# A change to a kernel

A Trainium2 kernel in Tile for eight cores. Each change is traced through the code before it is run; then its result is given, and at the end why.

## The inputs

From the reference program:

~~~python
kernel_name = 'mk_macaron_d1_jaxref_r8_d07b52'
~~~

The reference program's inputs, by name, type and shape, before any split over the cores:

~~~text
L0_attn_x: bfloat16 [4, 1024, 128]
L0_attn_w_qkv: bfloat16 [128, 384]
L0_attn_w_proj: bfloat16 [128, 128]
L0_ffn_router_w: bfloat16 [128, 14]
L0_ffn_rms_w: bfloat16 [14, 128]
L0_ffn_w1: bfloat16 [14, 128, 256]
L0_ffn_w2: bfloat16 [14, 256, 128]
L0_ffn_rms_w_s: bfloat16 [2, 128]
L0_ffn_w1_s: bfloat16 [2, 128, 256]
L0_ffn_w2_s: bfloat16 [2, 256, 128]
~~~

## The kernel

This version passes the check below.

~~~python
import math
import ml_dtypes
import numpy as np
import concourse.bass as bass
from concourse import mybir
from concourse.libnrt import PhysicalAddress, get_dma_mask_from_physical, logical_to_physical_core_id
F32 = mybir.dt.float32
BF16 = mybir.dt.bfloat16
U32 = mybir.dt.uint32
ACT = mybir.ActivationFunctionType
ALU = mybir.AluOpType
AX = mybir.AxisListType
EPS = 1e-5
RMS_EPS = 1.1920929e-07
GATE_EPS = 1e-9
NODE = 128
CHIP = 8
H, DH = 16, 8
FAR = -1024.0
EXP_RANGE = 82.0
SHIFT = -3.0
SCALE = DH ** -0.5
def input_shard_spec():
    return {"L0_attn_x": (("core_a", "core_b"), None, None)}
def _bf(a):
    return np.asarray(a, np.float32).astype(ml_dtypes.bfloat16)
def _split3(v):
    v = np.asarray(v, np.float64)
    hi = _bf(v).astype(np.float64)
    mid = _bf(v - hi).astype(np.float64)
    lo = _bf(v - hi - mid).astype(np.float64)
    return hi, mid, lo
def _tables():
    plain = np.array([2.0 ** (-0.5 * (i + 1)) for i in range(H)])
    hi, mid, lo = _split3(plain / SCALE)
    kc = np.zeros((2, 128, 8, 2, 64), np.float32)
    qc = np.zeros((2, 128, 512), np.float32)
    mk = np.zeros((2, 128, 64), np.float32)
    sc = np.zeros((128, 8), np.float32)
    tk = np.zeros((2, 1024), np.float32)
    tq = np.zeros((2, 128, 4), np.float32)
    u = np.arange(512)
    for par in range(2):
        tok_own = 2 * u + par
        tok_peer = 2 * u + 1 - par
        for r in range(4):
            for s, tok in enumerate((tok_own, tok_peer)):
                t2 = tok.reshape(8, 64)
                for j in range(3):
                    kc[par, 32 * r + 8 + j, :, s, :] = 8 * (t2 // 8)
                    kc[par, 32 * r + 11 + j, :, s, :] = t2 % 8
                for j in range(16):
                    kc[par, 32 * r + 16 + j, :, s, :] = (t2 % 128) // 8 == j
            qc[par, 32 * r + 14] = 8 * (tok_own // 8) + 4
            qc[par, 32 * r + 15] = 1
            for j in range(16):
                qc[par, 32 * r + 16 + j] = np.where(j > (tok_own % 128) // 8, FAR, 0.0)
        w = np.arange(64)
        ktok = np.concatenate([2 * w + par, 2 * w + 1 - par])
        qtok = 2 * w + par
        mk[par] = (ktok[:, None] <= qtok[None, :])
        tk[par] = np.stack([tok_own.reshape(8, 64), tok_peer.reshape(8, 64)], 1).reshape(-1)
        tq[par] = tok_own.reshape(4, 128).T
    for g in range(4):
        for r in range(4):
            h = 4 * g + r
            for j in range(2):
                sc[32 * r + 8 + 3 * j, g] = hi[h]
                sc[32 * r + 9 + 3 * j, g] = mid[h]
                sc[32 * r + 10 + 3 * j, g] = lo[h]
            sc[32 * r + 14, 4 + g] = -hi[h]
            sc[32 * r + 15, 4 + g] = SHIFT / SCALE
    kc = kc.reshape(2, 128, 1024)
    qc = qc[:, :, None, :] + sc[None, :, 0:4, None]
    lim = ((EXP_RANGE - 6.0 * plain) / (SCALE * 128 * 1.03)) ** 2
    gt = np.zeros((128, 130), np.float32)
    gt[:, 0:128] = np.kron(np.eye(16), np.ones((8, 8)))
    gt[:, 128] = np.repeat(lim ** 8, 8)
    gt[:, 129] = 1.0
    return kc, qc, mk, sc, tk, tq, gt, plain
def kernel(tc, ins, outs):
    nc = tc.nc
    x_in = ins["L0_attn_x"]
    out = outs[0]
    kc_np, qc_np, mk_np, sc_np, tk_np, tq_np, gt_np, slopes = _tables()
    kc_d = nc.inline_tensor(_bf(kc_np), name="kc_tab")
    qc_d = nc.inline_tensor(_bf(qc_np), name="qc_tab")
    mk_d = nc.inline_tensor(_bf(mk_np), name="mk_tab")
    idf_d = nc.inline_tensor(np.eye(128, dtype=np.float32), name="idf_tab")
    idb_d = nc.inline_tensor(_bf(np.eye(128)), name="idb_tab")
    sc_d = nc.inline_tensor(sc_np, name="sc_tab")
    tk_d = nc.inline_tensor(tk_np, name="tk_tab")
    tq_d = nc.inline_tensor(tq_np, name="tq_tab")
    gt_d = nc.inline_tensor(gt_np, name="gt_tab")
    misc_np = np.zeros((128, 24), np.float32)
    misc_np[:, 0:14] = np.arange(14)[None, :]
    misc_d = nc.inline_tensor(misc_np, name="misc_tab")
    parv = nc.vector.partition_id() % 2
    with (
        tc.sbuf_pool(name="const", bufs=1) as cp,
        tc.sbuf_pool(name="big", bufs=1) as bp,
        tc.sbuf_pool(name="work", bufs=2) as wp,
        tc.sbuf_pool(name="abuf", bufs=14) as ap_,
        tc.sbuf_pool(name="gbuf", bufs=4) as gp_,
        tc.sbuf_pool(name="pbuf", bufs=10) as pp_,
        tc.psum_pool(name="ps", bufs=1) as ps,
    ):
        class Bank:
            def __init__(self, tag, offset, bufs):
                self.kw = dict(tag=tag, offset=offset, bufs=bufs)
            def tile(self, shape, dtype, name):
                return ps.tile(shape, dtype, name=name, **self.kw)
        pz = Bank("z", 0, 2)
        pS = Bank("S", 0, 3)
        pSa = [Bank("S%d" % i, 4096 * i, 1) for i in range(3)]
        pye = Bank("ye", 8192, 2)
        pacc = Bank("acc", 12288, 1)
        pm = Bank("m", 14336, 1)
        xall = bp.tile([128, 4, 2, 128], BF16, name="xall")
        nc.sync.dma_start(xall[:], x_in[0].rearrange("(t p two) d -> p t two d", two=2, p=128))
        rms_b = cp.tile([16, 128], BF16, name="rms_b")
        nc.scalar.dma_start(rms_b[0:2, :], ins["L0_ffn_rms_w_s"][:])
        w1 = bp.tile([128, 16, 256], BF16, name="w1")
        w2 = bp.tile([128, 16, 2, 128], BF16, name="w2")
        nc.sync.dma_start(w1[:, 0:2], ins["L0_ffn_w1_s"][:].rearrange("e d f -> d e f"))
        nc.scalar.dma_start(rms_b[2:16, :], ins["L0_ffn_rms_w"][:])
        idb = cp.tile([128, 128], BF16, name="idb")
        nc.scalar.dma_start(idb[:], idb_d[:])
        nc.sync.dma_start(w1[:, 2:6], ins["L0_ffn_w1"][0:4].rearrange("e d f -> d e f"))
        idf = cp.tile([128, 128], F32, name="idf")
        nc.scalar.dma_start(idf[:], idf_d[:])
        rw_b = cp.tile([128, 14], BF16, name="rw_b")
        nc.scalar.dma_start(rw_b[:], ins["L0_ffn_router_w"][:])
        misc = cp.tile([128, 24], F32, name="misc")
        nc.scalar.dma_start(misc[:], misc_d[:])
        tl = cp.tile([128, 8], F32, name="tl")
        nc.vector.memset(tl[:], 0.0)
        nc.scalar.activation(tl[:], tl[:], ACT.Silu)
        warm = cp.tile([128, 512], BF16, name="warm")
        nc.vector.memset(warm[:], 0.0)
        half = cp.tile([128, 2], F32, name="half")
        nc.gpsimd.memset(half[:], -0.5)
        vaug = bp.tile([128, 8, 16, 32], BF16, name="vaug")
        nc.gpsimd.memset(vaug[:], 1.0)
        obuf = bp.tile([128, 4, 4, 2, 128], BF16, name="obuf")
        nc.vector.memset(obuf[:], 0.0)
        xt = bp.tile([128, 4, 128], BF16, name="xt")
        for a, b in ((4, 10), (10, 14)):
            nc.sync.dma_start(w1[:, 2 + a:2 + b], ins["L0_ffn_w1"][a:b].rearrange("e d f -> d e f"))
        nc.scalar.dma_start(w2[:, 0:2], ins["L0_ffn_w2_s"][:].rearrange("e (p c) d -> p e c d", c=2))
        for a, b in ((0, 4), (4, 10), (10, 14)):
            nc.sync.dma_start(w2[:, 2 + a:2 + b], ins["L0_ffn_w2"][a:b].rearrange("e (p c) d -> p e c d", c=2))
        par = nc.sync.partition_id() % 2
        wqkv = bp.tile([128, 3, 4, 4, 8], BF16, name="wqkv")
        nc.sync.dma_start(wqkv[:], ins["L0_attn_w_qkv"][:].rearrange("d (t g r k) -> d t g r k", t=3, g=4, r=4))
        qc = bp.tile([128, 4, 512], BF16, name="qc")
        nc.sync.dma_start(qc[:], qc_d[:][bass.ds(par, 1)].squeeze(0))
        kc = bp.tile([128, 2, 512], BF16, name="kc")
        nc.sync.dma_start(kc[:], kc_d[:].rearrange("two p (s n) -> two p s n", s=2)[bass.ds(par, 1)].squeeze(0))
        sc = cp.tile([128, 8], F32, name="sc")
        nc.sync.dma_start(sc[:], sc_d[:])
        gtab = cp.tile([128, 130], F32, name="gtab")
        nc.sync.dma_start(gtab[:], gt_d[:])
        mk = cp.tile([128, 64], BF16, name="mk")
        nc.sync.dma_start(mk[:], mk_d[:][bass.ds(par, 1)].squeeze(0))
        wpj = bp.tile([128, 128], BF16, name="wpj")
        nc.sync.dma_start(wpj[:], ins["L0_attn_w_proj"][:])
        def warmup(n):
            for _ in range(n):
                wz = pz.tile([128, 2, 512], F32, name="wz")
                nc.tensor.matmul(wz[:, 0], warm[:, 0:128], warm[:], start=True, stop=True)
        rmsT = cp.tile([128, 16], F32, name="rmsT")
        w1s = bp.tile([128, 16, 256], BF16, name="w1s")
        wqa = bp.tile([128, 2, 4, 4, 32], BF16, name="wqa")
        hown = bp.tile([128, 2, 256], BF16, name="hown")
        hpeer = bp.tile([128, 2, 256], BF16, name="hpeer")
        kaug = bp.tile([128, 4, 2, 512], BF16, name="kaug")
        qaug = bp.tile([128, 4, 512], BF16, name="qaug")
        x1 = bp.tile([128, 4, 128], F32, name="x1")
        x2 = bp.tile([128, 4, 128], F32, name="x2")
        def prep_w1(e, eng):
            eng.tensor_scalar(w1s[:, e], w1[:, e], rmsT[:, e:e + 1], None, ALU.mult)
        def ln_stats(src, n):
            mv = wp.tile([128, n, 2], F32, name="mv%d" % n)
            st = wp.tile([128, n, 6], F32, name="st%d" % n)
            for t in range(n):
                nc.vector.bn_stats(st[:, t], src[:, t])
            for t in range(n):
                nc.vector.bn_aggr(mv[:, t], st[:, t])
            return mv
        class Pre:
            pass
        def g_norm(p, src, n):
            mv = ln_stats(src, n)
            ab = wp.tile([128, 2, n], F32, name="ab%d" % n)
            nc.vector.tensor_scalar(ab[:, 1], mv[:, :, 1], 1.0 + RMS_EPS, RMS_EPS * EPS, ALU.mult, ALU.add)
            pw = wp.tile([128, 2, n], F32, name="pw%d" % n)
            nc.gpsimd.tensor_tensor(pw[:, 1], ab[:, 1], half[:, 0:n], ALU.pow)
            nc.vector.tensor_scalar(ab[:, 0], mv[:, :, 1], EPS, None, ALU.add)
            nc.gpsimd.tensor_tensor(pw[:, 0], ab[:, 0], half[:, 0:n], ALU.pow)
            yield
            xs = wp.tile([128, n, 128], F32, name="xs%d" % n)
            for t in range(n):
                nc.vector.tensor_scalar(xs[:, t], src[:, t], mv[:, t, 0:1], pw[:, 1, t:t + 1], ALU.subtract, ALU.mult)
            yield
            tp = pm.tile([128, n, 128], F32, name="tp%d" % n)
            for t in range(n):
                nc.tensor.transpose(tp[:, t], xs[:, t], idf[:])
            h16 = wp.tile([128, 128 * n], BF16, name="h16")
            p.h16 = h16[:]
            tpf = tp[:].rearrange("p t n -> p (t n)")
            nc.vector.tensor_copy(h16[:], tpf)
            p.lo = wp.tile([128, 128 * n], BF16, name="lo%d" % n)
            nc.vector.tensor_tensor(p.lo[:], tpf, h16[:], ALU.subtract)
            yield
            p.n = n
            p.hi = h16
            p.ir = wp.tile([128, n], F32, name="ir%d" % n)
            nc.vector.tensor_tensor(p.ir[:], pw[:, 0], ab[:, 1], ALU.mult)
            nc.vector.tensor_tensor(p.ir[:], p.ir[:], pw[:, 1], ALU.mult)
        def g_gates(p):
            n = p.n
            W = lambda shape, dt, name: wp.tile(shape, dt, name="%s_%d" % (name, n))
            lp = pm.tile([128, n, 14], F32, name="lp%d" % n)
            for t in range(n):
                nc.tensor.matmul(lp[:, t], p.hi[:, 128 * t:128 * t + 128], rw_b[:], start=True, stop=False)
                nc.tensor.matmul(lp[:, t], p.lo[:, 128 * t:128 * t + 128], rw_b[:], start=False, stop=True)
            lg = W([128, n, 14], F32, "lg")
            nc.vector.tensor_tensor(lg[:], lp[:], p.ir[:].unsqueeze(2).to_broadcast([128, n, 14]), ALU.mult)
            m8 = W([128, n, 8], F32, "m8")
            i8 = W([128, n, 8], U32, "i8")
            for t in range(n):
                nc.vector.max(m8[:, t], lg[:, t])
            ee = W([128, n, 2, 14], F32, "ee")
            d = W([128, n, 14], F32, "d")
            nc.vector.tensor_tensor(d[:], lg[:], m8[:, :, 0:1].to_broadcast([128, n, 14]), ALU.subtract)
            for t in range(n):
                nc.vector.max_index(i8[:, t], m8[:, t], lg[:, t])
            yield
            th = W([128, n, 14], F32, "th")
            nc.scalar.activation(th[:], d[:], ACT.Tanh, scale=0.5)
            idx = W([128, n, 2], F32, "idx")
            nc.vector.tensor_copy(idx[:], i8[:, :, 0:2])
            io = misc[:, 0:14].unsqueeze(1).to_broadcast([128, n, 14])
            o1 = W([128, n, 14], F32, "o1")
            o2 = W([128, n, 14], F32, "o2")
            nc.vector.tensor_tensor(o1[:], io, idx[:, :, 0:1].to_broadcast([128, n, 14]), ALU.is_equal)
            nc.vector.tensor_tensor(o2[:], io, idx[:, :, 1:2].to_broadcast([128, n, 14]), ALU.is_equal)
            yield
            nc.vector.tensor_scalar(th[:], th[:], -1.0, 1.0, ALU.mult, ALU.add)
            nc.vector.tensor_tensor(o1[:], o1[:], o2[:], ALU.add)
            rc = W([128, n, 14], F32, "rc")
            nc.vector.reciprocal(rc[:], th[:])
            nc.vector.tensor_scalar(ee[:, :, 0], rc[:], 2.0, -1.0, ALU.mult, ALU.add)
            nc.vector.tensor_tensor(ee[:, :, 1], ee[:, :, 0], o1[:], ALU.mult)
            yield
            sm = W([128, n, 2], F32, "sm")
            nc.vector.tensor_reduce(sm[:], ee[:], AX.X, ALU.add)
            dn = W([128, n], F32, "dn")
            nc.vector.scalar_tensor_tensor(dn[:], sm[:, :, 0], GATE_EPS, sm[:, :, 1], ALU.mult, ALU.add)
            nc.vector.reciprocal(dn[:], dn[:])
            p.gt = W([128, n, 16], F32, "gt")
            nc.vector.memset(p.gt[:, :, 0:2], 0.5)
            nc.vector.scalar_tensor_tensor(p.gt[:, :, 2:16], ee[:, :, 1], 0.5, dn[:].unsqueeze(2).to_broadcast([128, n, 14]), ALU.mult, ALU.mult)
        def run(*gens):
            for g in gens:
                for _ in g:
                    pass
        def u_z(k, h16):
            z = pz.tile([128, 2, 2, 256], F32, name="z")
            for e in range(2):
                for c in range(2):
                    nc.tensor.matmul(z[:, e, c], w1s[:, 2 * k + e, c::2], h16, start=True, stop=True)
            a = ap_.tile([128, 2, 2, 256], BF16, name="a")
            nc.scalar.activation(a[:], z[:], ACT.Silu)
            return a
        def u_ye(k, a):
            ye = pye.tile([128, 2, 2, 128], F32, name="ye")
            for t in range(2):
                for e in range(2):
                    for c in range(2):
                        nc.tensor.matmul(
                            ye[:, t, e], a[:, e, c, 128 * t:128 * t + 128], w2[:, 2 * k + e, c],
                            start=(t == 0 and e == 0 and c == 0), stop=(c == 1), skip_group_check=True,
                        )
            return ye
        class Ffn:
            def __init__(self, s, y, xin, dst, pooled):
                self.s, self.y, self.xin, self.dst, self.pooled = s, y, xin, dst, pooled
                self.late = []
                self.first = s == 0
                self.c = xin if not pooled else None
                self.acc = None
            def prod(self, k, ye, gt):
                gv = gt[:, :, 2 * k:2 * k + 2].unsqueeze(3).to_broadcast([128, 2, 2, 128])
                if k in self.pooled:
                    pr = gp_.tile([128, 2, 2, 128], F32, name="prf")
                    nc.vector.tensor_tensor(pr[:], ye[:], gv, ALU.mult)
                    if self.acc is None:
                        self.acc = pr
                    else:
                        nc.gpsimd.tensor_tensor(self.acc[:], self.acc[:], pr[:], ALU.add)
                    if k == self.pooled[-1]:
                        self.c = wp.tile([128, 2, 128], F32, name="cpool")
                        nc.gpsimd.tensor_tensor(self.c[:], self.acc[:, :, 0], self.xin, ALU.add)
                        nc.gpsimd.tensor_tensor(self.c[:], self.c[:], self.acc[:, :, 1], ALU.add)
                else:
                    pr = gp_.tile([128, 2, 2, 128], BF16, name="prb")
                    nc.vector.tensor_tensor(pr[:], ye[:], gv, ALU.mult)
                    self.late.append((k, pr))
            def accum(self):
                for k, pr in self.late:
                    for e in range(2):
                        nc.tensor.matmul(self.y, idb[:], pr[:, :, e], start=self.first, stop=True, skip_group_check=True)
                        self.first = False
                self.late = []
            def fold(self):
                self.accum()
                nc.vector.tensor_tensor(self.dst, self.y, self.c if not self.pooled else self.c[:], ALU.add)
        def g_attn_h(s):
            mv = ln_stats(x1[:, 2 * s:2 * s + 2], 2)
            va = wp.tile([128, 2], F32, name="va")
            nc.vector.tensor_scalar(va[:], mv[:, :, 1], EPS, None, ALU.add)
            rs = wp.tile([128, 2], F32, name="rs")
            nc.gpsimd.tensor_tensor(rs[:], va[:], half[:], ALU.pow)
            yield
            hn = wp.tile([128, 2, 128], BF16, name="hn")
            for t in range(2):
                nc.vector.tensor_scalar(hn[:, t], x1[:, 2 * s + t], mv[:, t, 0:1], rs[:, t:t + 1], ALU.subtract, ALU.mult)
            yield
            tp = pm.tile([128, 256], BF16, name="tpb")
            for t in range(2):
                nc.tensor.transpose(tp[:, 128 * t:128 * t + 128], hn[:, t], idb[:])
            nc.vector.tensor_copy(hown[:, s], tp[:])
        def phys(logical):
            return logical_to_physical_core_id(logical, 0, trn_type="TRN2")
        def engines(src, dst, n, skip=0):
            free = get_dma_mask_from_physical(src, dst)
            got = [e for e in range(16) if free >> e & 1][skip:skip + n]
            assert len(got) == n, (src, dst, free)
            return sum(1 << e for e in got)
        def send_peer(cc, s):
            for arm in tc.SwitchCoreId([mybir.EngineType.Pool], n=NODE):
                me = arm.pa.phys
                base = arm.logical - arm.logical % CHIP
                peer = phys(base + ((arm.logical % CHIP) ^ 1))
                pa = PhysicalAddress.from_phys(peer)
                cc.remote_dma(
                    hpeer[:, s], hown[:, s], remote_sem=cc.sems[s], pid=pa.pnc, routing_id=pa.rid,
                    dma_engine_mask=engines(me, peer, 8),
                )
            cc.wait_inc(cc.sems[s], 8, acquire=[hpeer[:, s]])
        def send_root(cc, sem, ts, fin):
            for arm in tc.SwitchCoreId([mybir.EngineType.Pool], n=NODE):
                me = arm.pa.phys
                rank = arm.logical % CHIP
                root = phys(arm.logical - rank)
                pa = PhysicalAddress.from_phys(root)
                ne = 8 // len(ts)
                for i, t in enumerate(ts):
                    cc.remote_dma(
                        obuf[:, t, rank // 2, rank % 2], fin[:, t % 2], remote_sem=sem, pid=pa.pnc, routing_id=pa.rid,
                        dma_engine_mask=engines(me, root, ne, ne * i),
                    )
                if rank == 0:
                    cc.wait_inc(sem, 64, acquire=[obuf[:, ts[0]:ts[-1] + 1]])
        def ho(s):
            return hown[:, s].rearrange("p (a n) -> p a n", a=4)
        def hp(s):
            return hpeer[:, s].rearrange("p (a n) -> p a n", a=4)
        def do_q(s, g):
            qp = pm.tile([128, 256], F32, name="qp")
            nc.tensor.matmul(qp[:], wqa[:, 0, g].rearrange("d r k -> d (r k)"), hown[:, s], start=True, stop=True)
            nc.vector.tensor_tensor(qaug[:, g, 256 * s:256 * s + 256], qp[:], qc[:, g, 256 * s:256 * s + 256], ALU.add)
        def put_k(kp, s, g, last):
            wk = wqa[:, 1, g].rearrange("d r k -> d (r k)")
            nc.tensor.matmul(kp[:, :, 0], wk, ho(s), start=True, stop=last, skip_group_check=True)
            nc.tensor.matmul(kp[:, :, 1], wk, hp(s), start=False, stop=last, skip_group_check=True)
        def do_k(s, g):
            kp = pm.tile([128, 4, 2, 64], F32, name="kp")
            put_k(kp[:], s, g, True)
            nc.vector.scalar_tensor_tensor(
                kaug[:, g, s], kp[:].rearrange("p a b n -> p (a b n)"), sc[:, 4 + g:5 + g], kc[:, s], ALU.add, ALU.add)
        def do_v(s):
            wv = wqkv[:, 2].rearrange("d g r k -> d (g r k)")
            vp = pm.tile([128, 4, 16, 8], F32, name="vp")
            for i, hx in enumerate((ho(s), hp(s))):
                for b in range(4):
                    nc.tensor.matmul(vp[64 * i:64 * i + 64, b].rearrange("p h k -> p (h k)"), hx[:, b], wv, start=True, stop=True, tile_position=(0, 64 * i))
            nc.vector.tensor_copy(vaug[:, 4 * s:4 * s + 4, :, 0:8].rearrange("p b h k -> p (b h) k"), vp[:].rearrange("p b h k -> p (b h) k"))
        def s_units(s, gs):
            b = 4 * s
            units = []
            for g in gs:
                if s:
                    units.append((512, [(g, 0, 0, 256, 0), (g, 1, 0, 256, 256)], False))
                    units.append((512, [(g, 2, 0, 256, 0), (g, 3, 0, 256, 256)], False))
                units.append((512, [
                    (g, b, 0, 64, 192), (g, b + 1, 64, 64, 128), (g, b + 2, 128, 64, 64), (g, b + 3, 192, 64, 0),
                    (g, b, 64, 192, 256), (g, b + 2, 192, 64, 448)], True))
            units.append((256, [(gs[0], b + 1, 128, 128, 0), (gs[1], b + 1, 128, 128, 128)], False))
            return units
        def pv_pieces(pieces, masked):
            if not masked:
                return pieces
            g, kb, q0, w, o = pieces[0]
            return [(g, kb, 0, 256, o)] + pieces[1:4] + pieces[5:]
        def attention(done):
            units = []
            for s in range(2):
                for gs in ((0, 1), (2, 3)):
                    us = s_units(s, gs)
                    for n, u in enumerate(us):
                        units.append((s, gs, n, len(us), u))
            accs = {}
            seen = set()
            pend = []
            def pv(item):
                s, gs, n, tot, (wid, pieces, masked), P = item
                if (s, gs[0]) not in accs:
                    pair = pacc.tile([128, 2, 256], F32, name="acc")
                    for n2, g in enumerate(gs):
                        accs[(s, g)] = pair[:, n2]
                for g, kb, q0, w, o in pv_pieces(pieces, masked):
                    for r in range(4):
                        nc.tensor.matmul(
                            accs[(s, g)][32 * r:32 * r + 32, q0:q0 + w], vaug[:, kb, 4 * g + r], P[r // 2][:, r % 2, o:o + w],
                            start=(s, gs, r) not in seen, stop=(n == tot - 1),
                            tile_position=(0, 32 * r), skip_group_check=True,
                        )
                        seen.add((s, gs, r))
                if n == tot - 1:
                    for g in gs:
                        ab = wp.tile([128, 256], BF16, name="accs%d" % g)
                        nc.vector.tensor_copy(ab[:], accs[(s, g)])
                        done[(s, g)] = ab
            for i, (s, gs, n, tot, u) in enumerate(units):
                wid, pieces, masked = u
                S = []
                for j in range(2):
                    S.append(pSa[j if i < 3 else (2 * i + j + 2) % 3].tile([128, 2, 512], F32, name="S"))
                for g, kb, q0, w, o in pieces:
                    for r in range(4):
                        nr = 32 if q0 + 256 * s == 64 * kb else 16
                        kr = kaug[32 * r:32 * r + nr, g, kb // 4, 128 * (kb % 4):128 * (kb % 4) + 128]
                        nc.tensor.matmul(
                            S[r // 2][:, r % 2, o:o + w], kr, qaug[32 * r:32 * r + nr, g, 256 * s + q0:256 * s + q0 + w],
                            start=True, stop=True, tile_position=(32 * r, 0),
                        )
                while len(pend) > (3 if i < 6 else 2 if i < 16 else 1):
                    pv(pend.pop(0))
                P = [pp_.tile([128, 2, 512], BF16, name="P") for _ in range(2)]
                for j in range(2):
                    nc.scalar.activation(P[j][:, :, 0:wid], S[j][:, :, 0:wid], ACT.Exp, scale=SCALE)
                    yield 2 * i + j
                    if masked:
                        v = P[j][:, :, 0:256].rearrange("p i (a n) -> p i a n", a=4)
                        eng = nc.gpsimd if j and s == 0 else nc.vector
                        eng.tensor_tensor(v, v, mk[:].unsqueeze(1).unsqueeze(1).to_broadcast([128, 2, 4, 64]), ALU.mult)
                pend.append((s, gs, n, tot, u, P))
            yield -2
            while pend:
                pv(pend.pop(0))
                yield -1
        def g_out(s, done):
            tp = pm.tile([128, 2, 16, 32], BF16, name="otp")
            for t in range(2):
                for g in range(4):
                    nc.tensor.transpose(tp[:, t, 4 * g:4 * g + 4].rearrange("p r k -> p (r k)"), done[(s, g)][:, 128 * t:128 * t + 128], idb[:])
            rec = wp.tile([128, 2, 16, 1], F32, name="rec")
            nc.vector.reciprocal(rec[:], tp[:, :, :, 8:9])
            o_ = wp.tile([128, 2, 16, 8], BF16, name="o_")
            nc.vector.tensor_tensor(o_[:], tp[:, :, :, 0:8], rec[:].to_broadcast([128, 2, 16, 8]), ALU.mult)
            os_ = [o_[:, 0], o_[:, 1]]
            yield
            tq = pm.tile([128, 2, 128], BF16, name="tq")
            for t in range(2):
                nc.tensor.transpose(tq[:, t], os_[t].rearrange("p h k -> p (h k)"), idb[:])
            oT = wp.tile([128, 2, 128], BF16, name="oT")
            nc.vector.tensor_copy(oT[:], tq[:])
            yield
            pp = pm.tile([128, 2, 128], F32, name="pp")
            for t in range(2):
                nc.tensor.matmul(pp[:, t], oT[:, t], wpj[:], start=True, stop=True)
            nc.vector.tensor_tensor(x2[:, 2 * s:2 * s + 2], pp[:], x1[:, 2 * s:2 * s + 2], ALU.add)
            yield
        flag = cp.tile([1, 1], mybir.dt.int32, name="flag")
        def g_guard():
            wq = wqkv[:, 0].rearrange("d g r k -> d (g r k)")
            wk = wqkv[:, 1].rearrange("d g r k -> d (g r k)")
            blk = gtab[:, 0:128]
            wv = wqkv[:, 2].rearrange("d g r k -> d (g r k)")
            pg = pm.tile([128, 3, 128], F32, name="pg")
            for j, w in enumerate((wq, wk, wv)):
                nc.tensor.matmul(pg[:, j], w, w, start=True, stop=True)
            gb = wp.tile([128, 3, 128], BF16, name="gb")
            nc.vector.tensor_tensor(gb[:], pg[:], blk.unsqueeze(1).to_broadcast([128, 3, 128]), ALU.mult)
            yield
            top = wp.tile([128, 1], F32, name="top")
            nc.vector.tensor_reduce(top[:], gb[:].rearrange("p a b -> p (a b)"), AX.X, ALU.max, apply_absolute_value=True)
            cur = None
            for lvl in range(3):
                pa = pm.tile([128, 2, 128], F32, name="pa")
                if lvl == 0:
                    nc.tensor.matmul(pa[:, 0], gb[:, 0], gb[:, 1], start=True, stop=True)
                    nc.tensor.matmul(pa[:, 1], gb[:, 1], gb[:, 0], start=True, stop=True)
                else:
                    nc.tensor.matmul(pa[:, 0], cur[:, 1], cur[:, 0], start=True, stop=True)
                    nc.tensor.matmul(pa[:, 1], cur[:, 0], cur[:, 1], start=True, stop=True)
                cur = wp.tile([128, 2, 128], BF16 if lvl < 2 else F32, name="gp%d" % lvl)
                nc.scalar.copy(cur[:], pa[:])
                yield
            pr = wp.tile([128, 128], F32, name="gpr")
            nc.vector.tensor_tensor(pr[:], cur[:, 0], cur[:, 1], ALU.mult)
            rs_ = wp.tile([128, 1], F32, name="grs")
            nc.vector.tensor_reduce(rs_[:], pr[:], AX.X, ALU.add)
            yield
            ph = pm.tile([128, 1], F32, name="ph")
            nc.tensor.matmul(ph[:], blk, rs_[:], start=True, stop=True)
            b1 = wp.tile([128, 1], F32, name="gb1")
            nc.vector.tensor_scalar(b1[:], ph[:], gtab[:, 128:129], None, ALU.is_gt)
            bad = wp.tile([128, 1], F32, name="gbad")
            nc.vector.scalar_tensor_tensor(bad[:], top[:], 16.0, b1[:], ALU.is_ge, ALU.add)
            yield
            pf = pm.tile([1, 1], F32, name="pf")
            nc.tensor.matmul(pf[:], bad[:], gtab[:, 129:130], start=True, stop=True)
            nc.vector.tensor_copy(flag[:], pf[:])
        def slow_attention():
            tkb = bp.tile([128, 1024], F32, name="tkb")
            nc.sync.dma_start(tkb[:], tk_d[:][bass.ds(par, 1)].squeeze(0).partition_broadcast(128))
            tqb = bp.tile([128, 4], F32, name="tqb")
            nc.sync.dma_start(tqb[:], tq_d[:][bass.ds(par, 1)].squeeze(0))
            far = bp.tile([128, 4, 1024], BF16, name="far")
            for t in range(4):
                nc.vector.tensor_scalar(far[:, t], tkb[:], tqb[:, t:t + 1], -1e30, ALU.is_gt, ALU.mult)
            for s in range(2):
                do_v(s)
            osl = bp.tile([128, 4, 16, 8], BF16, name="osl")
            for g in range(4):
                qf = bp.tile([128, 512], F32, name="qf")
                kf = bp.tile([128, 2, 512], F32, name="kf")
                for s in range(2):
                    qp = pm.tile([128, 256], F32, name="qp")
                    nc.tensor.matmul(qp[:], wqa[:, 0, g].rearrange("d r k -> d (r k)"), hown[:, s], start=True, stop=True)
                    nc.vector.tensor_copy(qf[:, 256 * s:256 * s + 256], qp[:])
                    kp = pm.tile([128, 4, 2, 64], F32, name="kp")
                    put_k(kp[:], s, g, True)
                    nc.vector.tensor_copy(kf[:, s], kp[:].rearrange("p a b n -> p (a b n)"))
                for r in range(4):
                    h = 4 * g + r
                    for t in range(4):
                        nk = 256 * (t + 1)
                        S = pS.tile([128, 2, 512], F32, name="S")
                        for c in range(0, nk, 512):
                            w = min(512, nk - c)
                            nc.tensor.matmul(
                                S[:, c // 512, 0:w], qf[32 * r:32 * r + 8, 128 * t:128 * t + 128], kf[32 * r:32 * r + 8, c // 512, 0:w],
                                start=True, stop=True, tile_position=(32 * r, 0))
                        fb = wp.tile([128, 1024], F32, name="fb")
                        nc.vector.scalar_tensor_tensor(fb[:, 0:nk], tkb[:, 0:nk], float(slopes[h]), far[:, t, 0:nk], ALU.mult, ALU.add)
                        nc.vector.scalar_tensor_tensor(
                            fb[:, 0:nk], S[:].rearrange("p a b -> p (a b)")[:, 0:nk], SCALE, fb[:, 0:nk], ALU.mult, ALU.add)
                        nm = wp.tile([128, 1], F32, name="nm")
                        nc.vector.tensor_reduce(nm[:], fb[:, 0:nk], AX.X, ALU.max, negate=True)
                        pf_ = wp.tile([128, 1024], BF16, name="pfb")
                        nc.scalar.activation(pf_[:, 0:nk], fb[:, 0:nk], ACT.Exp, bias=nm[:])
                        acc = pacc.tile([128, 32], F32, name="acc")
                        for kb in range(2 * t + 2):
                            pt = pm.tile([128, 128], BF16, name="pt")
                            nc.tensor.transpose(pt[:], pf_[:, 128 * kb:128 * kb + 128], idb[:])
                            pts = wp.tile([128, 128], BF16, name="pts")
                            nc.vector.tensor_copy(pts[:], pt[:])
                            nc.tensor.matmul(acc[:], pts[:], vaug[:, kb, h], start=(kb == 0), stop=(kb == 2 * t + 1))
                        rc_ = wp.tile([128, 1], F32, name="rcs")
                        nc.vector.reciprocal(rc_[:], acc[:, 8:9])
                        nc.vector.tensor_scalar(osl[:, t, h], acc[:, 0:8], rc_[:], None, ALU.mult)
            for t in range(4):
                tq_ = pm.tile([128, 128], BF16, name="tq")
                nc.tensor.transpose(tq_[:], osl[:, t].rearrange("p h k -> p (h k)"), idb[:])
                oT = wp.tile([128, 128], BF16, name="oTs")
                nc.vector.tensor_copy(oT[:], tq_[:])
                pp = pm.tile([128, 128], F32, name="pp")
                nc.tensor.matmul(pp[:], oT[:], wpj[:], start=True, stop=True)
                nc.vector.tensor_tensor(x2[:, t], pp[:], x1[:, t], ALU.add)
        def chain(*gens):
            for g in gens:
                yield from g
        ov = out[:].rearrange("b (t p q) d -> p t b (q d)", t=4, q=2)
        ENG = {mybir.EngineType.Activation, mybir.EngineType.PE, mybir.EngineType.DVE, mybir.EngineType.Pool}
        with tc.collective(
            replica_groups=[list(range(8))], shared_outs=[hpeer[:], obuf[:]], sems=5,
        ) as cc:
            P1 = Pre(), Pre()
            seq = [(s, k) for s in range(2) for k in range(8)]
            with tc.manual_schedule(engines=ENG):
                nc.vector.tensor_copy(xt[:], xall[:, :, bass.ds(parv, 1)].squeeze(2))
                warmup(8)
                rmp = pm.tile([128, 16], BF16, name="rmp")
                nc.tensor.transpose(rmp[:], rms_b[:], idb[0:16, 0:16])
                warmup(5)
                nc.scalar.copy(rmsT[:], rmp[:])
                for e in range(4):
                    nc.scalar.activation(w1s[:, e], w1[:, e], ACT.Copy, scale=rmsT[:, e:e + 1])
                a = []
                def z_next():
                    s, k = seq[len(a)]
                    a.append(u_z(k, P1[s].h16))
                nA, nB = (g_norm(P1[s], xt[:, 2 * s:2 * s + 2], 2) for s in range(2))
                gA, gB = (g_gates(P1[s]) for s in range(2))
                next(nA)
                warmup(2)
                next(nA)
                prep_w1(4, nc.vector)
                prep_w1(5, nc.vector)
                for e in range(10, 13):
                    prep_w1(e, nc.gpsimd)
                next(nA)
                z_next()
                run(nA)
                next(gA)
                z_next()
                prep_w1(6, nc.vector)
                prep_w1(7, nc.vector)
                next(gA)
                next(nB)
                for e in range(13, 16):
                    prep_w1(e, nc.gpsimd)
                nc.gpsimd.memset(wqa[:], 0.0)
                for t in range(2):
                    nc.gpsimd.tensor_copy(wqa[:, t, :, :, 0:8], wqkv[:, t])
                z_next()
                z_next()
                next(gA)
                prep_w1(8, nc.vector)
                prep_w1(9, nc.vector)
                run(gA)
                late_pre = chain(nB, gB)
                ye = {}
                yt = pacc.tile([128, 2, 2, 128], F32, name="y")
                F = [Ffn(s, yt[:, s], xt[:, 2 * s:2 * s + 2], x1[:, 2 * s:2 * s + 2], (1, 2, 3)) for s in range(2)]
                def do_ye(n):
                    ye[n] = u_ye(seq[n][1], a[n])
                LATE = (6, 7)
                upto = (6, 7, 8, 9, 10, 11, 11, 12, 13, 14, 15, 16)
                def step(n):
                    if n + 1 < 8 + LATE[0] and n + 1 not in ye:
                        do_ye(n + 1)
                    s, k = seq[n]
                    F[s].accum()
                    F[s].prod(k, ye[n], P1[s].gt)
                    while len(a) < (upto[n] if n < 12 else 16):
                        z_next()
                        if len(a) == 16:
                            nc.scalar.activation(tl[:], a[15][:, 0, 0, 0:8], ACT.Exp)
                    next(late_pre, None)
                    if 3 <= n <= 8 or n in (11, 12):
                        next(guard, None)
                do_ye(0)
                z_next()
                guard = g_guard()
                for n in range(9):
                    step(n)
                F[0].fold()
                hA = g_attn_h(0)
                next(hA)
                step(9)
                next(hA)
                run(hA)
                step(10)
            send_peer(cc, 0)
            with tc.manual_schedule(engines=ENG):
                step(11)
                do_q(0, 0)
                step(12)
                run(guard)
                do_q(0, 1)
                step(13)
                do_k(0, 0)
                F[1].fold()
            fin = [wp.tile([128, 2, 128], BF16, name="fin") for _ in range(2)]
            def ffn2(P2, a2, f):
                ys = []
                def f_z():
                    s, k = seq[len(a2)]
                    a2.append(u_z(k, P2[s].h16))
                yt2 = pacc.tile([128, 2, 2, 128], F32, name="y")
                F2 = [Ffn(s, yt2[:, s], x2[:, 2 * s:2 * s + 2], fin[s][:], ((1, 2, 3), (1, 2))[s]) for s in range(2)]
                def f_ye(n):
                    ys.append((n, u_ye(seq[n][1], a2[n])))
                def f_prod():
                    n, ye_ = ys.pop(0)
                    s, k = seq[n]
                    F2[s].accum()
                    F2[s].prod(k, ye_, P2[s].gt)
                    if k == 7:
                        F2[s].fold()
                for n in range(15):
                    next(f, None)
                    while len(a2) < min(16, n + 3):
                        f_z()
                    f_ye(n)
                    if len(ys) > 1:
                        f_prod()
                f_prod()
                yl = []
                for i in range(2):
                    y = pye.tile([128, 2, 128], F32, name="yel")
                    for e in range(2):
                        for c in range(2):
                            nc.tensor.matmul(
                                y[:, e], a2[15][:, e, c, 128 * i:128 * i + 128], w2[:, 14 + e, c],
                                start=(e == 0 and c == 0), stop=(c == 1), skip_group_check=True)
                    yl.append(y)
                F2[1].accum()
                cf = wp.tile([128, 2, 128], F32, name="cf")
                nc.vector.tensor_tensor(cf[:], yt2[:, 1], F2[1].c[:], ALU.add)
                for i in range(2):
                    for e in range(2):
                        nc.vector.scalar_tensor_tensor(
                            fin[1][:, i] if e else cf[:, i], yl[i][:, e], P2[1].gt[:, i, 14 + e:15 + e], cf[:, i], ALU.mult, ALU.add)
            def late_ffn():
                y = pacc.tile([128, 2, 128], F32, name="yl")
                G = Ffn(0, y[:], x1[:, 2:4], x1[:, 2:4], ())
                for k in LATE:
                    ye_ = u_ye(k, a[8 + k])
                    G.accum()
                    G.prod(k, ye_, P1[1].gt)
                    yield
                G.fold()
            def fast():
                p0, p1 = Pre(), Pre()
                done = {}
                a2 = []
                att = attention(done)
                with tc.manual_schedule(engines=ENG):
                    L = late_ffn()
                    for i in att:
                        if i == 0:
                            do_k(0, 1)
                            next(L)
                        elif i == 2:
                            do_q(0, 2)
                            next(L)
                        elif i == 3:
                            do_k(0, 2)
                        elif i == 5:
                            do_v(0)
                        elif i == 6:
                            do_q(0, 3)
                            run(L)
                        elif i == 7:
                            do_k(0, 3)
                            hB = g_attn_h(1)
                            next(hB)
                        elif i == 8:
                            next(hB)
                        elif i == 9:
                            run(hB)
                            break
                send_peer(cc, 1)
                with tc.manual_schedule(engines=ENG):
                    f = None
                    def z2():
                        s, k = seq[len(a2)]
                        a2.append(u_z(k, p0.h16))
                    for i in att:
                        if i in QH:
                            do_q(1, QH.index(i))
                        elif i == VH:
                            do_v(1)
                        elif i in KH:
                            do_k(1, KH.index(i))
                        if i == 18:
                            f = chain(g_out(0, done), g_norm(p0, x2[:, 0:2], 2), g_gates(p0))
                        elif i == -2:
                            nc.scalar.activation(tl[:], tl[:], ACT.Silu)
                            run(f)
                            z2()
                        elif i == -1:
                            z2()
                        if f and i >= 0 and i % 2 == 0:
                            next(f, None)
                    while len(a2) < 3:
                        z2()
                    f = chain(g_out(1, done), g_norm(p1, x2[:, 2:4], 2), g_gates(p1))
                    ffn2((p0, p1), a2, f)
            def slow():
                L = late_ffn()
                run(L)
                run(g_attn_h(1))
                send_peer(cc, 1)
                slow_attention()
                p0, p1 = Pre(), Pre()
                run(g_norm(p0, x2[:, 0:2], 2), g_gates(p0))
                run(g_norm(p1, x2[:, 2:4], 2), g_gates(p1))
                ffn2((p0, p1), [], iter(()))
            QH = (10, 12, 21, 27)
            VH = 16
            KH = (14, 17, 25, 31)
            unsafe = nc.values_load(flag[0:1, 0:1], min_val=0, max_val=256)
            with tc.If(unsafe == 0, preferred_fallthrough_block=True) as arms:
                fast()
            with arms.Else():
                slow()
            for i, ts in enumerate(((0, 1), (2,), (3,))):
                send_root(cc, cc.sems[2 + i], ts, fin[ts[0] // 2])
                for t in ts:
                    (nc.scalar if t == 3 else nc.sync).dma_start(ov[:, t], obuf[:, t].rearrange("p b q d -> p b (q d)"))
~~~

## The check

Each version is built for the chip and then run in the instruction-level simulator with its race detector on. The run must end, and the outputs must be finite and agree with the reference within bounds. A version can fail by a data race, a semaphore race, a deadlock, NaN or inf, wrong values, a read of memory that it has not written, or a refusal by the build. The simulator fills memory that was never written with NaN and refuses most reads of bytes that still belong to an earlier tile. Tile gives a tile its slot at its first write; tiles of one tag take their slots in the order in which the code first writes them, while other ready work may be reordered; a deadlock over slots is found when the kernel is built.

## Change 1, to the kernel above

~~~diff
--- before.py
+++ after.py
@@ -684,7 +684,7 @@
                     s, k = seq[len(a2)]
                     a2.append(u_z(k, P2[s].h16))
                 yt2 = pacc.tile([128, 2, 2, 128], F32, name="y")
-                F2 = [Ffn(s, yt2[:, s], x2[:, 2 * s:2 * s + 2], fin[s][:], ((1, 2, 3), (1, 2))[s]) for s in range(2)]
+                F2 = [Ffn(s, yt2[:, s], x2[:, 2 * s:2 * s + 2], fin[s][:], ((1, 2, 3, 4, 5), (1, 2))[s]) for s in range(2)]
                 def f_ye(n):
                     ys.append((n, u_ye(seq[n][1], a2[n])))
                 def f_prod():
@@ -695,7 +695,8 @@
                     if k == 7:
                         F2[s].fold()
                 for n in range(15):
-                    next(f, None)
+                    for _ in range(2 if n in (1, 5) else 1):
+                        next(f, None)
                     while len(a2) < min(16, n + 3):
                         f_z()
                     f_ye(n)
@@ -775,14 +776,12 @@
                         elif i == -2:
                             nc.scalar.activation(tl[:], tl[:], ACT.Silu)
                             run(f)
-                            z2()
-                        elif i == -1:
-                            z2()
                         if f and i >= 0 and i % 2 == 0:
                             next(f, None)
-                    while len(a2) < 3:
-                        z2()
                     f = chain(g_out(1, done), g_norm(p1, x2[:, 2:4], 2), g_gates(p1))
+                    z2()
+                    next(f)
+                    z2()
                     ffn2((p0, p1), a2, f)
             def slow():
                 L = late_ffn()
~~~

### Trace

1. The hunks, in order.
   - Hunk 1 changes the pooled set of `F2[0]` in `ffn2` from `(1, 2, 3)` to `(1, 2, 3, 4, 5)`. It touches tags "prf" and "prb" in `gp_` (4 slots each), "cpool" in `wp`, and the PSUM tile `yt2` in the acc bank.
   - Hunk 2 makes `ffn2` advance `f` twice at n = 1 and n = 5. It touches the m bank and the `wp` tiles of `g_out`, `g_norm` and `g_gates`.
   - Hunk 3 drops `z2()` at i == -2 and i == -1 and the fill to 3. After the attention loop it issues `z2()`, `next(f)`, `z2()`. It touches tags "z", "a" and "m".

2. Hunk 1, the products. `prod` tests `k in self.pooled`. For s = 0, k = 0 goes to "prb" and `late`; k = 1 creates a "prf" tile that becomes `self.acc`; k = 2, 3, 4, 5 each create a "prf" tile that is added into `acc` on GpSimd. At `k == self.pooled[-1]`, now 5, `self.c` is built. k = 6 and 7 go to `late`, and the fold comes at k = 7. So each expert pair is counted once: {0, 6, 7} through the PE and {1..5} through `acc`. `self.c` exists before `fold` reads it.

3. Does "prf" run out of slots? Five tiles of the tag pass through four slots while the first, `acc`, lives until the two adds that build `c`. After k = 4 the slots hold acc, pr2, pr3 and pr4. pr5 is first written by a VectorE multiply in `prod(5)`.
   - If slots went strictly round, pr5 would need the slot of `acc`, whose last reads follow pr5: a cycle that the build would find.
   - The allocator is described as taking slots from a free pool at the first write, with a release that depends on a tile's accessors. pr2's accessors are the VectorE write and the add `self.acc[:] += pr[:]` on GpSimd, both issued in `prod(2)`, before pr5. That slot can be released, and pr5 waits at most for that add.
   - The GpSimd add of k = 2 waits on nothing later than `prod(2)`. No cycle under a free pool. The passing code never keeps one "prf" tile across four successors; this remains the main doubt.

4. The following half: `F2[1]` pools (1, 2), so its `acc` is written at k = 1 of s = 1, sequence index 9. `F2[0].acc` is last read in `prod` at index 5. Slots are free by then. "cpool" has two slots; the tiles of `F[0]` and `F[1]` are last read by their folds, before `ffn2`, so `F2[0]` and `F2[1]` each find one.

5. Hunk 1, the accumulation bits. `accum` uses `start=self.first`, and `first` is true only for s = 0. Is the first identity matmul still the first write in that bank? `late` receives k = 0, and the `accum` before `prod(1)` issues it with start=True. The Trainium skill's PSUM page says that a starting matmul clears the bits of the whole bank in the quadrants it writes, leaving the data, and that a later matmul without it overwrites where the bit is clear. `yt2[:, 1]` is a disjoint column range, first written with start=False onto clear bits after index 8. pairs 6 and 7 add onto `yt2[:, 0]`, whose bits are set. Values agree; two products move from bf16 to fp32.

6. Legality of the extra GpSimd work: `self.acc`, `pr`, `xin` (a slice of `x2`) and `c` are all fp32 in SBUF. The PSUM operand `ye` is read by `nc.vector.tensor_tensor`, with one PSUM input and `gv` from SBUF. No new kind of operand.

7. Hunk 2, the calls of `f`. The segments of the chain are: 1 otp, rec, o_; 2 tq, oT; 3 pp, x2; 4 statistics, pw; 5 xs; 6 tp, h16, lo; 7 ir, logits; 8 tanh, o1, o2; 9 ee; 10 gt. New placement: segment 1 before `ffn2`; n=0: 2; n=1: 3 and 4; n=2: 5; n=3: 6; n=4: 7; n=5: 8 and 9; n=6: 10.

8. Is `p1.h16` set before its first Python use? `f_z` picks `P2[1].h16` at index 8, reached when `n + 3` is 9, so n = 6. Segment 6 runs at n = 3. `p1.gt` is first read in `prod` of index 8, issued at n = 9; segment 10 runs at n = 6. `x2[:, 2:4]` is written in segment 3 and read in segment 4, in that order. All definitions precede their uses.

9. Bank m has one slot. Does a segment keep an m tile across a yield? otp is read by `reciprocal` and the multiply in segment 1; tq by the copy in 2; pp by the add in 3; tp by the copy and the subtract in 6; lp by the multiply in 7. Each is released inside its segment, so running 3 with 4, or 8 with 9, nests nothing: 4, 8 and 9 use no m tile.

10. `wp` tags have two slots. "h16" goes P1[0], P1[1], p0, p1; p1 needs the slot of P1[1], last read by z of `a[15]`, long before. p0's tile stays live to index 7 (issued at n = 5) in the other slot. "gt_2" goes likewise: P1[1]'s last reader is `late_ffn`. Advancing the chain does not change the order within any tag.

11. Hunk 3, the a tiles. Is a2 full enough when `u_ye` needs it? Two `z2` calls give a2 length 2; at n = 0 `while len(a2) < min(16, n + 3)` issues index 2 before `f_ye(0)`. Middle trip n = 7 fills to 10; n = 13 fills to 16, and `a2[15]` is there for the tail. `p0.h16` exists, since p0's chain is finished before `f` is rebound.

12. Hunk 3, PSUM overlay. "z" covers bytes 0 to 8191, over S0 and S1; "ye" covers 8192 to 12287, over S2. The last Exp of the attention is issued before the -2 yield, so z written later still has all S readers ahead. `next(f)` needs `done[(1, g)]`; the last `pv` calls come in the -1 trips, and the loop has ended, so all four keys exist. PE order is then z(0), otp transposes, z(1): the transposes wait for VectorE copies of the acc bank, which wait only on pv matmuls already issued. `yt2` reuses the acc bank after those copies. Two z tiles fit the two slots.

13. The slow arm calls `ffn2((p0, p1), [], iter(()))`. The doubled `next(f, None)` returns None each time, and the fill at n = 0 makes three a tiles as before. No semaphore or remote transfer is touched: `send_peer`, `send_root` and their counts are unchanged. "fin" is still fully written by `F2[0].fold` and the `F2[1]` tail.

14. Weighing: no ordering or value fault follows from the lines. The riskiest new access is the first write of the fifth "prf" tile with `acc` live, closed by `nc.gpsimd.tensor_tensor(self.acc[:], self.acc[:], pr[:], ALU.add)`, which frees the k = 2 tile earlier in every order. If slots went in strict rotation, a deadlock at build would be met first. The forecast is a pass.

Verdict before the run: it passes the check (chance of passing: 77 in 100).

### Result

The version deadlocked.

~~~text
concourse.bass_interp.DeadlockException: Deadlock detected!
Tile gt_2_2112 (needed by I-2113, InstMemset from kernel.py::263) is waiting for a slot of tag 'gt_2' (without tag= or offset=, a tile's tag is its name) of pool 'work' (bufs=2); all of that tag's slots are held by gt_2_1843, gt_2_534.
Tile ye_2144 (needed by I-2145, InstMatmult from kernel.py::282) is waiting for a slot of tag 'ye' (without tag= or offset=, a tile's tag is its name) of pool 'ps' (bufs=2); all of that tag's slots are held by ye_2095, ye_2122.
If the tiles on a line above must be live at the same time, raise bufs= for their tag or give some of them another tag.
If tiles on the same bytes must be live at the same time, give one of them other bytes, for example with offset= or a larger ring window.
Core 0, ins I-2114, InstTensorScalarPtr from kernel.py::264 deadlocked waiting for instruction I-2113, InstMemset from kernel.py::263 to start in instruction I-2114
Core 0, ins I-2132, InstTensorTensor from kernel.py::298 deadlocked waiting for instruction I-2114, InstTensorScalarPtr from kernel.py::264 to start in instruction I-2132
Core 0, ins I-2133, InstTensorTensor from kernel.py::302 deadlocked waiting for instruction I-2132, InstTensorTensor from kernel.py::298 to complete in instruction I-2133
Core 0, ins I-2135, InstTensorTensor from kernel.py::305 deadlocked waiting for instruction I-2133, InstTensorTensor from kernel.py::302 to complete in instruction I-2135
Core 0, ins I-2136, InstTensorTensor from kernel.py::306 deadlocked waiting for instruction I-2133, InstTensorTensor from kernel.py::302 to complete in instruction I-2136
Core 0, ins I-2136, InstTensorTensor from kernel.py::306 deadlocked waiting for instruction I-2135, InstTensorTensor from kernel.py::305 to complete in instruction I-2136
Core 0, ins I-2146, InstMatmult from kernel.py::282 deadlocked waiting for instruction I-2145, InstMatmult from kernel.py::282 to start in instruction I-2146
[cut]
~~~

## Trying a fix

I-2113 is the memset of p1's `gt_2_2112`. The tag has two slots. `gt_2_1843` is p0's; `gt_2_534` is likely P1[1]'s, read by `late_ffn` in both arms, so the code of `slow()` still holds it while the fast arm runs. Hunks 2 and 3 bring segment 10 to n = 6. VectorE then has the memset before the products of indices 5, 6 and 7, which read p0's gates. I-2132, the "prf" product of index 5, waits behind I-2114; ye_2144 (index 7) waits for ye_2095 and ye_2122. Originally segment 10 ran at n = 9, after index 7's product at n = 8. The remainder is cut. Three gate tiles must be live, so the tag needs three slots; that keeps the earlier placement, where delaying segment 10 would undo it.

~~~diff
--- before.py
+++ after.py
@@ -260,5 +260,5 @@
             nc.vector.scalar_tensor_tensor(dn[:], sm[:, :, 0], GATE_EPS, sm[:, :, 1], ALU.mult, ALU.add)
             nc.vector.reciprocal(dn[:], dn[:])
-            p.gt = W([128, n, 16], F32, "gt")
+            p.gt = wp.tile([128, n, 16], F32, name="gt_%d" % n, bufs=3)
             nc.vector.memset(p.gt[:, :, 0:2], 0.5)
             nc.vector.scalar_tensor_tensor(p.gt[:, :, 2:16], ee[:, :, 1], 0.5, dn[:].unsqueeze(2).to_broadcast([128, n, 14]), ALU.mult, ALU.mult)
~~~

With three slots P1[1], p0 and p1 each hold one, so the memset no longer waits for p0's readers. The extra slot is 128 bytes per partition. "h16" has no such holder: every z of P1[1] comes before the branch. The fifth "prf" tile was not reached and could hide a second deadlock, but its k = 2 tile is free after an earlier add. "a" keeps two tiles across the branch and has twelve slots left. A pass is likely. Chance of passing: 87 in 100.

The patched version passed the check.

The run confirms that the third slot removes the deadlock with five pooled products in place; the patched version was not run on a chip. The patch cures the fault and gives up nothing of the change, only 128 bytes per partition. Delaying segment 10 to n = 9 is another place to mend, untried; "would undo it" says too much, since the other segments would stay early. "Three gate tiles must be live" also says too much: in the fast arm P1[1]'s tile has had its last read, and only its slot is still held, so the third slot is one remedy and not the only one.

## Why change 1 failed

A tile's release depends on all its accessors, also those in the other arm of an If, so a slot can stay held after the last read in the arm at hand. A write on an engine kept in program order must get its slot through work that does not itself wait behind that write. Before the change, segment 10 at n = 9 followed the last product that read `p0.gt`, at n = 8, and that protected these lines.

On a chip. The build stops while the instructions are being ordered, so no program exists and nothing reaches a chip.

The trace in hindsight. Step 10 went wrong: ""gt_2" goes likewise: P1[1]'s last reader is `late_ffn`. Advancing the chain does not change the order within any tag." It took the slot as free once the fast arm has run `late_ffn`, but the printed `slow()` also begins with `L = late_ffn()`.

Order within the tag was the wrong test. What changed is the position of the write relative to the reads of `p0.gt`. Step 8 had the number, segment 10 at n = 6. It checked only that the definition precedes its use at n = 9, not that `p0.gt` is still read up to n = 8.

Steps 3 and 14 put the main risk on "prf". The patched version passes with the five pooled products and the four slots of that tag unchanged, so that doubt was unfounded. The statement in step 14 that no ordering fault follows from the lines was false, because it rested on step 10.

To carry over. When a generator that allocates a tagged tile is advanced earlier on an engine kept in program order, check which slots are free at the new place: a tile also read in the other arm of an If may still hold its slot, and if every slot is held by such a tile or by one whose last reader comes later on the same engine or waits for work that does, the write closes a cycle.
